# A change to a kernel

A Trainium2 kernel in raw Bass. Each change is traced through the code before it is run; then its result is given, and at the end why.

## The inputs

From the reference program:

~~~python
kernel_name = 'mk_gnn_preln_d1_gnn_r8_3a1a56'
_drawn_inputs = setup_inputs
def setup_inputs(seed: int=0):
    np.random.seed(seed)
    _w = jnp.asarray
    def _rec_inputs():
        import jax
        import jax.numpy as jnp
        _gk = jax.random.key(seed)
        x = -0.0009044 + 1 * jax.random.normal(jax.random.fold_in(_gk, 1), (12500, 32), jnp.float32)
        src = jax.random.randint(jax.random.fold_in(_gk, 2), (400000,), 0, 12500, jnp.int32)
        dst = jax.random.randint(jax.random.fold_in(_gk, 3), (400000,), 0, 12500, jnp.int32)
        _o = jnp.argsort(dst, stable=True)
        src = src[_o]
        dst = dst[_o]
        edge_attr_32 = 0.000196303 + 1.00016 * jax.random.normal(jax.random.fold_in(_gk, 11), (400000, 32), jnp.float32)
        return (x, src, dst, edge_attr_32)
    x, src, dst, edge_attr_32 = _rec_inputs()
    def _L0_gnn_setup():
        import jax, jax.numpy as jnp
        import numpy as np
        N_NODES = 6250
        N_EDGES = 100000
        X_DIM = 32
        E_DIM = 32
        HID = 64
        OUT = 32
        key = jax.random.key(seed)
        ks = jax.random.split(key, 6)
        x = jax.random.normal(ks[0], (N_NODES, X_DIM), dtype=jnp.float32)
        edge_index = jax.random.randint(ks[1], (2, N_EDGES), 0, N_NODES, dtype=jnp.int64)
        edge_attr = jax.random.normal(ks[2], (N_EDGES, E_DIM), dtype=jnp.float32)
        in_dim = 2 * X_DIM + E_DIM
        W1 = jax.random.normal(ks[3], (in_dim, HID), dtype=jnp.float32) * (1.0 / np.sqrt(in_dim))
        b1 = jnp.zeros((HID,), dtype=jnp.float32)
        W2 = jax.random.normal(ks[4], (HID, OUT), dtype=jnp.float32) * (1.0 / np.sqrt(HID))
        b2 = jnp.zeros((OUT,), dtype=jnp.float32)
        return {'x': x, 'edge_index': edge_index, 'edge_attr': edge_attr, 'W1': W1, 'b1': b1, 'W2': W2, 'b2': b2}
    _L0_gnn_all = _L0_gnn_setup()
    _L0_gnn_in = {k: v for k, v in _L0_gnn_all.items() if k in ('W1', 'b1', 'W2', 'b2')}
    del _L0_gnn_all
    return {'x': x, 'src': src, 'dst': dst, 'edge_attr_32': edge_attr_32, 'L0_gnn_W1': _L0_gnn_in['W1'], 'L0_gnn_b1': _L0_gnn_in['b1'], 'L0_gnn_W2': _L0_gnn_in['W2'], 'L0_gnn_b2': _L0_gnn_in['b2']}
def setup_inputs(seed=0):
    import zlib
    import numpy as np
    out = dict(_drawn_inputs(seed))
    spreads = {'L0_gnn_b1': (0.0, 0.1), 'L0_gnn_b2': (0.0, 0.1)}
    factors = {}
    for name, (base, spread) in spreads.items():
        noise = np.random.default_rng([zlib.crc32(name.encode()), seed]).standard_normal(out[name].shape)
        drawn = base * np.exp(spread * noise) if base else spread * noise
        out[name] = jnp.asarray(drawn.astype(out[name].dtype))
    for name, factor in factors.items():
        out[name] = (out[name] * factor).astype(out[name].dtype)
    return out
~~~

## The kernel

This version passes the check below. Parts that the changes do not touch are left out, as marked.

~~~python
from contextlib import ExitStack
import concourse.bass as bass
from concourse import mybir
F32, BF16, I16, I32, U32 = mybir.dt.float32, mybir.dt.bfloat16, mybir.dt.int16, mybir.dt.int32, mybir.dt.uint32
ALU = mybir.AluOpType
ACT = mybir.ActivationFunctionType
AX_X = mybir.AxisListType.X
N, E, F, HID = 12500, 400000, 32, 64
EPS = 1e-5
P = 128
A = 4
LANES = P // A
R = 16
BLK = LANES * R
assert LANES == F == 32
G = -(-E // (A * BLK))
while (E - G * BLK) % (A - 1):
    G += 1
LEN = G * BLK
S = (E - LEN) // (A - 1)
assert 0 < S <= LEN and (A - 1) * S + LEN == E
PN, NJ = 125, 100
assert PN * NJ == N
EP = E // PN
SEARCH = 640
BLOCKS = E // SEARCH
assert BLOCKS * SEARCH == E
HB = 5
NHB = NJ // HB
SLOTS = 4
PAIRS = (G - 1) // 2
assert G % 2 == 1 and PAIRS % 2 == 0
PICKS = 2
PARTS = 3
FOLD = 4
TILES = -(-N // (FOLD * P))
CT = 5
CHUNKS = TILES // CT
FOLD_BITS = FOLD.bit_length() - 1
assert CHUNKS * CT == TILES and N % FOLD == 0 and FOLD == 1 << FOLD_BITS and FOLD * F == P
RING = 2
assert PICKS * CHUNKS % RING == 0
PLACES = ((0, 2, 1), (0, 1, 1), (0, 2, 1), (0, 1, 1))
assert sum(map(sum, PLACES)) == PICKS * CHUNKS and PICKS == 2 and sum(map(sum, PLACES[:2])) == CHUNKS
PAD = 2 * SLOTS * BLK
ZCOL = 1000
ZDMAS = E * F // (P * ZCOL)
CLEARS_IN_FLIGHT, CLEARED_EARLY = 3, 4
assert ZDMAS * P * ZCOL == E * F
D = 16
def wait(eng, sem, v):
    if not isinstance(v, int) or v > 0:
        eng.wait_ge(sem, v)
def over_pairs(eng, first_group, pair):
    first_group()
    for half in range(2):
        pair(half, half, 1)
    with eng.Fori(0, PAIRS // 2 - 1) as i:
        for half in range(2):
            pair(i * 2 + (half + 2), half, i + 2)
def over_groups(eng, step):
    def pair(j, half, turn):
        for m in range(2):
            step(j * 2 + (m + 1), half * 2 + m, turn)
    over_pairs(eng, lambda: step(0, SLOTS - 1, 0), pair)
def before(g, slot, turn):
    return g - 1, (slot - 1) % SLOTS, turn - (slot == 0)
LAST = (G - 1, SLOTS - 1, PAIRS // 2)
def is_first(turn):
    return isinstance(turn, int) and turn == 0
def gathers_by(slot, turn):
    full = slot == SLOTS - 1
    if isinstance(turn, int) and turn <= 1:
        return (turn + full) * (R * D)
    return turn * ((R - PICKS) * D) + (PICKS * D + full * R * D)
def chunk_at(slot, place, m):
    return sum(map(sum, PLACES[:slot])) + sum(PLACES[slot][:place]) + m
def build(nc, x, src, dst, edge_attr, W1, b1, W2, b2, out):
    ctx = ExitStack()
    with ctx:
        def sb(name, shape, dt=F32):
            return ctx.enter_context(nc.sbuf_tensor(name, shape, dt))
        def bank(name):
            return ctx.enter_context(nc.psum_tensor(name, [P, 512], F32))
        def sem(name):
            return ctx.enter_context(nc.semaphore(name))
        src_pad = nc.dram_tensor("src_pad", [E + PAD], I32, kind="Internal").ap()
        h_dram = nc.dram_tensor("h_dram", [N, F], F32, kind="Internal").ap()
        dst_dram = nc.dram_tensor("dst_dram", [BLOCKS, SEARCH], I16, kind="Internal").ap()
        same_dram = nc.dram_tensor("same_dram", [E], BF16, kind="Internal").ap()
        first_rows = nc.dram_tensor("first_rows", [E + N, F], F32, kind="Internal").ap()
        run_max = nc.dram_tensor("run_max", [A * LEN + 1, F], F32, kind="Internal").ap()
        x_sb = sb("x_sb", [PN, NJ, F])
        h_sb = sb("h_sb", [PN, NJ, F])
        work_all = sb("work", [P, 2 * NJ * F])
        work = work_all[0:PN, :]
        table_f = work_all[:, NJ * F:NJ * F + TILES * P].rearrange("p (t f) -> p t f", f=P)
        centred = work[:, 0:NJ * F].rearrange("p (j f) -> p j f", f=F)
        squared = work[:, NJ * F:2 * NJ * F].rearrange("p (j f) -> p j f", f=F)
        out_sb = work[:, 0:NJ * F].rearrange("p (j f) -> p j f", f=F)
        mean = sb("mean", [PN, NJ])
        var = sb("var", [PN, NJ])
        std = sb("std", [PN, NJ])
        rstd = sb("rstd", [PN, NJ])
        node_i = sb("node_i", [PN, NJ], I32)
        node = sb("node", [PN, NJ])
        below_node = sb("below_node", [PN, NJ])
        coarse = sb("coarse", [PN, NJ])
        fine = sb("fine", [PN, NJ])
        ended = sb("ended", [PN, NJ])
        block = sb("block", [PN, NJ])
        first = sb("first", [PN, NJ])
        nxt = sb("nxt", [PN, NJ])
        empty = sb("empty", [PN, NJ])
        tmp = sb("tmp", [PN, NJ])
        scatter_at = sb("scatter_at", [PN, NJ])
        last = sb("last", [PN, NJ])
        gather_at = sb("gather_at", [PN, NJ])
        junk = sb("junk", [PN, 2, SEARCH], I16)
        signs = sb("signs", [PN, 2, BLOCKS], BF16)
        ends_i = sb("ends_i", [1, BLOCKS], I32)
        ends_f = sb("ends_f", [1, BLOCKS])
        ends = sb("ends", [PN, BLOCKS])
        search_ix = sb("search_ix", [PN, 2 * HB], U32)
        scatter_ix = sb("scatter_ix", [PN, 2 * HB], U32)
        scatter_h = sb("scatter_h", [PN, 2, HB, F])
        gather_ix = sb("gather_ix", [PN, 2 * HB], U32)
        gathered_max = sb("gathered_max", [PN, 2, HB, F])
        carry_part = sb("carry_part", [PN, HB, F])
        start_ix = sb("start_ix", [A, 1], U32)
        start_rows = sb("start_rows", [A, F])
        start_i = sb("start_i", [PN, A - 1], I32)
        start_node = sb("start_node", [PN, A - 1])
        at_start = sb("at_start", [PN, A - 1, NJ])
        carry = sb("carry", [PN, A - 1, F])
        dst_i = sb("dst_i", [PN, EP], I32)
        dst_16 = sb("dst_16", [PN, EP], I16)
        before_i = sb("before_i", [PN, 1], I32)
        same = sb("same", [PN, EP], BF16)
        table = sb("table", [P, TILES, PARTS, P], BF16)
        column_i = sb("column_i", [P, TILES], I32)
        column = sb("column", [P, TILES])
        fold = sb("fold", [P, 1])
        ident = sb("ident", [P, P])
        add_fold = sb("add_fold", [P, F])
        pick_i = sb("pick_i", [P, SLOTS, PICKS], I32)
        pick_f = sb("pick_f", [P, SLOTS, PICKS])
        pick_all = sb("pick_all", [P, SLOTS * P], I16)
        pick_column = sb("pick_column", [P, SLOTS * P], I16)
        pick_fold = sb("pick_fold", [P, SLOTS * P], I16)
        onehot = sb("onehot", [P, RING, CT, SLOTS * P], BF16)
        picked_rows = sb("picked_rows", [P, PICKS, SLOTS * P])
        ea_in = sb("ea_in", [P, SLOTS, R, F])
        first_in = sb("first_in", [P, SLOTS, R, F])
        block_rows = [t[0:PN].rearrange("p s r f -> p (s r f)").bitcast(I16)[:, 0:HB * SEARCH].rearrange("p (k e) -> p k e", k=HB)
                      for t in (ea_in, first_in)]
        ones = sb("ones", [1, PN])
        spread = sb("spread", [A, A, F], BF16)
        w1_x = sb("w1_x", [P, 2, 2, HID])
        w1_dst = sb("w1_dst", [P, 2, HID])
        w2_blk = sb("w2_blk", [P, 2, F])
        b1_col = sb("b1_col", [P, 1])
        b2_col = sb("b2_col", [P, 1])
        src_in = sb("src_in", [P, SLOTS, R, F])
        same_in = sb("same_in", [A, SLOTS, BLK], BF16)
        src_ix = sb("src_ix", [P, SLOTS, R], U32)
        x_t = sb("x_t", [P, 2, 2, BLK])
        dst_t = sb("dst_t", [P, 2, BLK])
        hid = sb("hid", [P, 2, 2, BLK])
        zeros = hid[:, :, :, :].rearrange("p b q e -> p (b q e)")[:, 0:ZCOL]
        v_t = sb("v_t", [P, 2, BLK])
        max_t = sb("max_t", [P, 2, BLK])
        max_out = sb("max_out", [P, SLOTS + 1, R, F])
        ps_same = [bank("ps_same0"), bank("ps_same1")]
        ps_hid = [bank("ps_hid0"), bank("ps_hid1")]
        ps_v = bank("ps_v")
        ps_all, ps_rows, ps_pick = bank("ps_all"), bank("ps_rows"), bank("ps_pick")
        ps_ends = [ps_rows, ps_pick]
        x_loaded, dst_loaded, ends_loaded = sem("x_loaded"), sem("dst_loaded"), sem("ends_loaded")
        weights_loaded, starts_loaded = sem("weights_loaded"), sem("starts_loaded")
        h_written, dst_written, same_written = sem("h_written"), sem("dst_written"), sem("same_written")
        rows_cleared = [sem(f"rows_cleared{c}") for c in range(CLEARS_IN_FLIGHT)]
        zero_row_written, start_rows_read, start_rows_written = sem("zero_row_written"), sem("start_rows_read"), sem("start_rows_written")
        next_shifted = sem("next_shifted")
        zeros_made, consts_made, numbers_made = sem("zeros_made"), sem("consts_made"), sem("numbers_made")
        ln_step, std_made, h_made = sem("ln_step"), sem("std_made"), sem("h_made")
        node_ready = sem("node_ready")
        dst_ready, same_made, ends_ready, ends_bcast, ends_copied = sem("dst_ready"), sem("same_made"), sem("ends_ready"), sem("ends_bcast"), sem("ends_copied")
        block_made = sem("block_made")
        coarse_done, search_staged, fine_done = sem("coarse_done"), sem("search_staged"), sem("fine_done")
        blocks_read = [sem("blocks_read0"), sem("blocks_read1")]
        place_step, first_made = sem("place_step"), sem("first_made")
        scatter_staged = sem("scatter_staged")
        scattered = [sem("scattered0"), sem("scattered1")]
        ea_loaded = [sem(f"ea_loaded{s}") for s in ("0", "1", "_first")]
        first_loaded = [sem(f"first_loaded{s}") for s in ("0", "1", "_first")]
        same_loaded = [sem(f"same_loaded{s}") for s in ("0", "1", "_first")]
        ix_loaded = [sem(f"ix_loaded{s}") for s in ("0", "1", "_first")]
        max_stored = [sem(f"max_stored{s}") for s in ("0", "1", "_first")]
        src_gathered = [sem(f"src_gathered{s}") for s in range(SLOTS)]
        gathers_begun, loads_begun = sem("gathers_begun"), sem("loads_begun")
        same_spread, first_turned, ea_turned, src_turned = sem("same_spread"), sem("first_turned"), sem("ea_turned"), sem("src_turned")
        dst_filled = sem("dst_filled")
        hid_summed = [sem("hid_summed0"), sem("hid_summed1")]
        hid_made = [sem("hid_made0"), sem("hid_made1")]
        v_summed, v_copied, max_scanned, max_turned = sem("v_summed"), sem("v_copied"), sem("max_scanned"), sem("max_turned")
        table_padded, table_loaded, table_step, src_padded = sem("table_padded"), sem("table_loaded"), sem("table_step"), sem("src_padded")
        picks_loaded, picks_converted, picks_spread, picks_ready = sem("picks_loaded"), sem("picks_converted"), sem("picks_spread"), sem("picks_ready")
        picks_split, onehot_made, onehot_used = sem("picks_split"), sem("onehot_made"), sem("onehot_used")
        rows_masked, rows_added, pick_placed = sem("rows_masked"), sem("rows_added"), sem("pick_placed")
        carry_loaded, gather_staged, final_step, final_done, out_written = sem("carry_loaded"), sem("gather_staged"), sem("final_step"), sem("final_done"), sem("out_written")
        max_gathered = [sem("max_gathered0"), sem("max_gathered1")]
        def by_group(t):
            return bass.AP(t.tensor, 0, [[S * F, A], [R * F, LANES], [BLK * F, G], [1, R * F]])
        ea_view = by_group(edge_attr)
        first_view = by_group(first_rows)
        src_view = bass.AP(src.tensor, 0, [[S, A], [R, LANES], [BLK, G], [1, R]]).bitcast(U32)
        padded_src_view = bass.AP(src_pad.tensor, 0, [[S, A], [R, LANES], [BLK, G + 2], [1, R]]).bitcast(U32)
        pick_view = bass.AP(src_pad.tensor, R - PICKS, [[S, A], [R, LANES], [BLK, G + 2 * SLOTS], [1, PICKS]])
        same_view = bass.AP(same_dram.tensor, 0, [[S, A], [BLK, G], [1, BLK]])
        max_view = run_max[0:A * LEN, :].rearrange("(a g p r) f -> a p g (r f)", a=A, g=G, p=LANES)
        dst_flat = dst.rearrange("(p e) -> p e", p=PN)
        def chunk(a):
            return slice(a * LANES, (a + 1) * LANES)
        block_ = ctx.enter_context(nc.Block())
        ea_rows = ea_in[:, :, :, :].rearrange("p s r f -> p s (r f)")
        first_rows_in = first_in[:, :, :, :].rearrange("p s r f -> p s (r f)")
        max_rows = max_out[:, :, :, :].rearrange("p s r f -> p s (r f)")
        def all_stored(eng):
            for half in range(2):
                eng.wait_ge(max_stored[half], A * D * PAIRS // 2)
            eng.wait_ge(max_stored[2], A * D)
        def all_cleared(eng):
            for c in range(CLEARS_IN_FLIGHT):
                eng.wait_ge(rows_cleared[c], D * len(range(c, ZDMAS, CLEARS_IN_FLIGHT)))
        def halves(eng, to, fr, sem_):
            cut = PN // 16 * 16
            for lo, hi in ((0, cut), (cut, PN)):
                eng.dma_start(to[lo:hi], fr[lo:hi]).then_inc(sem_, D)
        @block_.sync
        def _(sp):
            cleared = first_rows[0:E, :].rearrange("n f -> (n f)").rearrange("(z p c) -> z p c", p=P, c=ZCOL)
            def clear(z0, z1):
                for z in range(z0, z1):
                    wait(sp, rows_cleared[z % CLEARS_IN_FLIGHT], D * (z // CLEARS_IN_FLIGHT))
                    sp.dma_start(cleared[z], zeros[:, :]).then_inc(rows_cleared[z % CLEARS_IN_FLIGHT], D)
            def load(tile, view, loaded, g, count, which, slot, turned=0):
                for a in range(A):
                    sp.dma_start(tile[chunk((a + turned) % A), slot:slot + count],
                                 view[a, :, bass.ds(g, count), :]).then_inc(loaded[which], D)
            def load_picks(ahead):
                for a in range(A):
                    sp.dma_start(pick_i[chunk(a)], pick_view[a, :, bass.ds(ahead * SLOTS + (SLOTS + 1), SLOTS), :]).then_inc(picks_loaded, D)
            halves(sp, x_sb, x.rearrange("(p j) f -> p j f", p=PN), x_loaded)
            sp.dma_start(ends_i[:, :], dst.rearrange("(o b e) -> o b e", o=1, e=SEARCH)[:, :, SEARCH - 1],
                         allow_slow_non_contiguous=True).then_inc(ends_loaded, D)
            halves(sp, dst_i, dst_flat, dst_loaded)
            sp.dma_start(before_i[1:PN, :], dst_flat[0:PN - 1, EP - 1:EP],
                         allow_slow_non_contiguous=True).then_inc(dst_loaded, D)
            sp.dma_start(start_ix[:, :], bass.AP(dst.tensor, 0, [[S, A], [1, 1]]).bitcast(U32),
# ... lines 261 to 273 left out
            for a in range(2):
                sp.dma_start(w2_blk[a * HID:(a + 1) * HID, a, :], W2).then_inc(weights_loaded, D)
                sp.dma_start(b1_col[a * HID:(a + 1) * HID, :], b1.rearrange("(f o) -> f o", o=1)).then_inc(weights_loaded, D)
            sp.wait_ge(dst_ready, 1)
            halves(sp, dst_dram.rearrange("b e -> (b e)").rearrange("(p e) -> p e", p=PN), dst_16, dst_written)
            clear(0, CLEARED_EARLY)
            sp.wait_ge(h_made, 1)
            halves(sp, h_dram.rearrange("(p j) f -> p j f", p=PN), h_sb, h_written)
            sp.wait_ge(same_made, 3)
            halves(sp, same_dram.rearrange("(p e) -> p e", p=PN), same, same_written)
            sp.wait_ge(h_written, 2 * D)
            sp.wait_ge(table_padded, 1)
# ... lines 286 to 300 left out
            sp.dma_start(nxt[0:PN - 1, NJ - 1:NJ], first[1:PN, 0:1], allow_slow_non_contiguous=True).then_inc(next_shifted, D)
            sp.wait_ge(same_written, 2 * D)
            def load_rows(g, count, which, slot):
                wait(sp, ea_turned, (g - SLOTS + count) * 2)
                sp.sem_inc(loads_begun, 1)
                load(ea_rows, ea_view, ea_loaded, g, count, which, slot, turned=A // 2)
                if isinstance(g, int) and g == 0:
                    for s in scattered:
                        sp.wait_ge(s, D * HB * NHB // 2)
                wait(sp, max_scanned, g - SLOTS + count)
                sp.sem_inc(loads_begun, 1)
                sp.dma_start(same_in[:, slot:slot + count, :], same_view[:, bass.ds(g, count), :]).then_inc(same_loaded[which], D)
                load(first_rows_in, first_view, first_loaded, g, count, which, slot)
            def store(g, count, which, slot):
                sp.wait_ge(max_turned, g + count)
                sp.sem_inc(loads_begun, 1)
                for a in range(A):
                    sp.dma_start(max_view[a, :, bass.ds(g, count), :], max_rows[chunk(a), slot:slot + count, :]).then_inc(max_stored[which], D)
            def load_indices(g, half, turn):
                for slot in (half * 2, half * 2 + 1):
                    sp.wait_ge(src_gathered[slot], gathers_by(slot, turn - 1))
                    sp.sem_inc(loads_begun, 1)
                load(src_ix, padded_src_view, ix_loaded, g, 2, half, half * 2)
            def load_pair(j, half, turn):
                g = j * 2 + 1
                load_rows(g, 2, half, half * 2)
                if not isinstance(j, int):
                    load_indices(g + 2, 1 - half, turn + half)
                    store(g - 4, 2, half, half * 2)
                if half == 1:
                    sp.wait_ge(picks_converted, turn)
                    sp.sem_inc(loads_begun, 1)
                    load_picks(turn)
# ... lines 334 to 339 left out
            sp.dma_start(carry[:, :, :], bass.AP(run_max.tensor, S * F, [[0, PN], [LEN * F, A - 1], [1, F]])).then_inc(carry_loaded, D)
            with sp.Fori(0, NHB // 2) as i:
                sp.wait_ge(final_done, i * 2 + 2)
                cols = bass.ds(i * (2 * HB), 2 * HB)
# ... lines 344 to 347 left out
        def _(pool):
# ... lines 349 to 356 left out
            pool.wait_ge(consts_made, 5)
            pool.iota(column_i[:, :], pattern=[[P, TILES]], base=0, channel_multiplier=1).then_inc(numbers_made, 1)
            pool.affine_select(out=ident[:, :], in_=ident[:, :], compare_op=ALU.not_equal, fill=1.0,
                               base=0, pattern=[[-1, P]], channel_multiplier=1).then_inc(numbers_made, 1)
            pool.affine_select(out=spread[:, :, :], in_=spread[:, :, :], compare_op=ALU.not_equal, fill=1.0,
                               base=0, pattern=[[-1, A], [0, F]], channel_multiplier=1).then_inc(numbers_made, 1)
            def gather_group(g, slot, turn):
                pool.wait_ge(ix_loaded[2 if is_first(turn) else slot // 2], (A * D) * (1 if is_first(turn) else turn))
                wait(pool, src_turned, (g - SLOTS + 1) * 2)
                pool.sem_inc(gathers_begun, 1)
                for r in range(R if isinstance(g, int) else R - PICKS):
                    pool.indirect_dma_start(
                        out=src_in[:, slot, r, :], out_offset=None, in_=h_dram[:, :],
                        in_offset=bass.IndirectOffsetOnAxis(ap=src_ix[:, slot, r:r + 1], axis=0),
                    ).then_inc(src_gathered[slot], D)
            def read_blocks(hb, half):
                pool.wait_ge(search_staged, hb + 1)
                pool.sem_inc(gathers_begun, 1)
                for k in range(HB):
                    pool.indirect_dma_start(
                        out=block_rows[half][:, k, :], out_offset=None, in_=dst_dram[:, :],
                        in_offset=bass.IndirectOffsetOnAxis(ap=search_ix[:, half * HB + k:half * HB + k + 1], axis=0),
                    ).then_inc(blocks_read[half], D)
            pool.wait_ge(dst_written, 2 * D)
            for half in range(2):
                read_blocks(half, half)
# ... lines 383 to 388 left out
            gather_group(2, 1, 1)
            with pool.Fori(1, NHB // 2) as i:
                for half in range(2):
                    read_blocks(i * 2 + half, half)
            gather_group(3, 2, 1)
            pool.wait_ge(start_rows_written, D)
            all_cleared(pool)
            with pool.Fori(0, NHB // 2) as i:
                for half in range(2):
                    pool.wait_ge(scatter_staged, i * 2 + half + 1)
# ... lines 399 to 405 left out
            gather_group(4, 3, 1)
            with pool.Fori(0, PAIRS // 2 - 1) as i:
                for slot in range(SLOTS):
                    gather_group(i * SLOTS + (SLOTS + 1 + slot), slot, i + 2)
            all_stored(pool)
            pool.wait_ge(zero_row_written, D)
            with pool.Fori(0, NHB // 2) as i:
                for half in range(2):
                    pool.wait_ge(gather_staged, i * 2 + half + 1)
# ... lines 415 to 421 left out
        def _(act):
# ... lines 423 to 425 left out
            def count_blocks(j, buf):
                wait(act, coarse_done, j - 1)
                nc.scalar.activation(signs[:, buf, :], ends[:, :], ACT.Sign, bias=below_node[:, bass.ds(j, 1)], scale=-1.0,
                                     accum_out=coarse[:, bass.ds(j, 1)]).then_inc(coarse_done, 1)
# ... lines 430 to 433 left out
            act.wait_ge(dst_loaded, 3 * D)
            nc.scalar.copy(dst_16[:, :], dst_i[:, :]).then_inc(dst_ready, 1)
            act.dma_start(src_pad[0:E].rearrange("(p e) -> p e", p=P), src.rearrange("(p e) -> p e", p=P)).then_inc(src_padded, D)
            act.wait_ge(zeros_made, 1)
            act.dma_start(src_pad[E:E + PAD].rearrange("(p e) -> p e", p=P), zeros[:, 0:PAD // P].bitcast(I32)).then_inc(src_padded, D)
            with act.Fori(1, HB) as i:
                for buf in range(2):
                    count_blocks(i * 2 + buf, buf)
            act.wait_ge(ln_step, 7)
            nc.scalar.activation(std[:, :], var[:, :], ACT.Sqrt).then_inc(std_made, 1)
            with act.Fori(HB, NJ // 2) as i:
                for buf in range(2):
                    count_blocks(i * 2 + buf, buf)
# ... lines 447 to 474 left out
        def _(pe):
# ... lines 476 to 481 left out
            pe.wait_ge(ends_copied, 2)
            pe.wait_ge(table_step, 1 + 2 * FOLD + 2 * PARTS - 1)
            def look_up(slot, turn, place):
                for m in range(0 if is_first(turn) else PLACES[slot][place]):
# ... lines 486 to 489 left out
                    pe.wait_ge(onehot_made, (turn - 1) * (PICKS * CHUNKS) + (n + 1))
                    for t in range(CT):
                        for part in range(PARTS):
                            mm = nc.tensor.matmul(ps_rows[:, :], table[:, c * CT + t, part, :], onehot[:, n % RING, t, :],
                                                  start=(c + t + part == 0),
                                                  stop=(c == CHUNKS - 1 and t == CT - 1 and part == PARTS - 1))
                    mm.then_inc(onehot_used, 1)
            def layer_two(g, slot, turn, ahead=True):
# ... lines 498 to 511 left out
                    pe.wait_ge(picks_converted, turn + (1 - k))
                    wait(pe, picks_ready, batch)
                    for m in range(SLOTS):
                        mm = nc.tensor.matmul(ps_all[:, m * P:(m + 1) * P], pick_f[:, m, k:k + 1].broadcast_to([P, P]), ident[:, :],
                                              start=True, stop=True)
                    mm.then_inc(picks_spread, 1)
            def step(g, slot, turn):
                par = (slot + 1) % 2
                which, landed = (2, 1) if is_first(turn) else (slot // 2, turn)
                pe.wait_ge(same_loaded[which], landed * D)
                wait(pe, max_scanned, g - 1)
                nc.tensor.matmul(ps_same[par][:, :], spread[:, :, :].rearrange("k a f -> k (a f)"), same_in[:, slot, :],
                                 start=True, stop=True).then_inc(same_spread, 1)
                if not is_first(turn):
                    layer_two(*before(g, slot, turn))
                pe.wait_ge(dst_filled, g + 1)
                for q in range(2):
                    wait(pe, hid_made[q], g)
                    rows = slice(q * 2 * F, (q + 1) * 2 * F)
                    nc.tensor.matmul(ps_hid[q][:, :], w1_dst[rows, :, :].rearrange("k a h -> k (a h)"), dst_t[rows, par, :],
                                     start=True, stop=False)
                if slot == 0 and not isinstance(g, int):
                    pe.wait_ge(rows_masked, turn * 2 - 2)
                    for k in range(PICKS):
                        for a in range(A):
                            mm = nc.tensor.matmul(ps_pick[chunk(a), k * SLOTS * LANES:(k + 1) * SLOTS * LANES], add_fold[:, :],
                                                  picked_rows[:, k, :].rearrange("k (m a l) -> k m a l", m=SLOTS, a=A)[:, :, a, :],
                                                  start=True, stop=True)
                    mm.then_inc(rows_added, 1)
                look_up(slot, turn, 0)
                pe.wait_ge(ea_turned, 2 * g + 2)
                if not isinstance(g, int):
                    pe.wait_ge(pick_placed, (g - SLOTS) * 2)
                pe.wait_ge(src_turned, 2 * g + 2)
                for q in range(2):
                    nc.tensor.matmul(ps_hid[q][:, :], w1_x[:, q, :, :].rearrange("k a h -> k (a h)"), x_t[:, par, q, :],
                                     start=False, stop=True).then_inc(hid_summed[q], 1)
            over_groups(pe, step)
            layer_two(*LAST, ahead=False)
        @block_.vector
        def _(dve):
            V = nc.vector
            dve.wait_ge(ends_loaded, D)
            V.tensor_copy(ends_f[:, :], ends_i[:, :]).then_inc(ends_ready, 1)
            dve.wait_ge(numbers_made, 5)
            V.tensor_copy(node[:, :], node_i[:, :]).then_inc(node_ready, 1)
            dve.wait_ge(node_ready, 1)
            V.tensor_scalar(below_node[:, :], node[:, :], -0.5, None, ALU.add).then_inc(node_ready, 1)
            def stage_search(hb, half):
                cols = bass.ds(hb * HB, HB)
                dve.wait_ge(coarse_done, hb * HB + HB)
                V.tensor_scalar(ended[:, cols], coarse[:, cols], 0.5, BLOCKS / 2, ALU.mult, ALU.add).then_inc(block_made, 1)
                dve.wait_ge(block_made, hb + 1)
                V.tensor_scalar(search_ix[:, half * HB:(half + 1) * HB], ended[:, cols], float(BLOCKS - 1), None, ALU.min).then_inc(search_staged, 1)
            dve.wait_ge(x_loaded, 2 * D)
            V.tensor_reduce(mean[:, :], x_sb[:, :, :], AX_X, ALU.add).then_inc(ln_step, 1)
            dve.wait_ge(ln_step, 1)
            V.tensor_scalar(mean[:, :], mean[:, :], 1.0 / F, None, ALU.mult).then_inc(ln_step, 1)
            dve.wait_ge(ln_step, 2)
            V.tensor_tensor(centred, x_sb[:, :, :], mean[:, :].unsqueeze(2).broadcast_to([PN, NJ, F]), ALU.subtract).then_inc(ln_step, 1)
            dve.wait_ge(ln_step, 3)
            V.tensor_tensor(squared, centred, centred, ALU.mult).then_inc(ln_step, 1)
            dve.wait_ge(ln_step, 4)
            V.tensor_reduce(var[:, :], squared, AX_X, ALU.add).then_inc(ln_step, 1)
            dve.wait_ge(ln_step, 5)
            V.tensor_scalar(var[:, :], var[:, :], 1.0 / F, EPS, ALU.mult, ALU.add).then_inc(ln_step, 2)
            stage_search(0, 0)
            stage_search(1, 1)
            dve.wait_ge(std_made, 1)
            V.reciprocal(rstd[:, :], std[:, :]).then_inc(ln_step, 1)
            dve.wait_ge(ln_step, 8)
            V.scalar_tensor_tensor(out=h_sb[:, :, :], in0=centred, scalar=0.0,
                                   in1=rstd[:, :].unsqueeze(2).broadcast_to([PN, NJ, F]),
                                   op0=ALU.max, op1=ALU.mult).then_inc(h_made, 1)
            V.memset(table_f[:, TILES - 1, :], 0.0).then_inc(table_padded, 1)
            dve.wait_ge(dst_loaded, 3 * D)
            V.memset(before_i[0:1, :], -1).then_inc(same_made, 1)
            V.tensor_tensor(same[:, 1:EP], dst_i[:, 1:EP], dst_i[:, 0:EP - 1], ALU.is_equal).then_inc(same_made, 1)
            dve.wait_ge(same_made, 1)
            V.tensor_tensor(same[:, 0:1], dst_i[:, 0:1], before_i[:, :], ALU.is_equal).then_inc(same_made, 1)
            V.tensor_copy(column[:, :], column_i[:, :]).then_inc(table_step, 1)
            for q in range(FOLD):
                V.memset(fold[q * F:(q + 1) * F, :], float(q)).then_inc(table_step, 1)
                V.tensor_copy(add_fold[q * F:(q + 1) * F, :], ident[q * F:(q + 1) * F, q * F:(q + 1) * F]).then_inc(table_step, 1)
            dve.wait_ge(table_loaded, 2 * D)
            for part in range(PARTS):
                V.tensor_copy(table[:, :, part, :], table_f).then_inc(table_step, 1)
                dve.wait_ge(table_step, 2 + 2 * FOLD + 2 * part)
                if part < PARTS - 1:
                    V.tensor_tensor(table_f, table_f, table[:, :, part, :], ALU.subtract).then_inc(table_step, 1)
                    dve.wait_ge(table_step, 3 + 2 * FOLD + 2 * part)
            def count_below(hb, half, landed):
                dve.wait_ge(blocks_read[half], landed)
                for k in range(HB):
                    col = bass.ds(hb * HB + k, 1)
                    if k >= 2:
                        dve.wait_ge(fine_done, hb * HB + (k - 1))
                    V.tensor_scalar(junk[:, k % 2, :], block_rows[half][:, k, :], node[:, col], None, ALU.is_lt, ALU.add,
                                    accum_out=fine[:, col]).then_inc(fine_done, 1)
                dve.wait_ge(fine_done, hb * HB + HB)
            with dve.Fori(0, NHB // 2 - 1) as i:
                for half in range(2):
                    count_below(i * 2 + half, half, i * (D * HB) + D * HB)
                    stage_search(i * 2 + (half + 2), half)
            for half in range(2):
                count_below(NHB - 2 + half, half, D * HB * NHB // 2)
            V.tensor_scalar(block[:, :], ended[:, :], float(BLOCKS - 1), None, ALU.min).then_inc(block_made, 1)
            dve.wait_ge(block_made, NHB + 1)
            V.scalar_tensor_tensor(out=first[:, :], in0=block[:, :], scalar=float(SEARCH), in1=fine[:, :],
                                   op0=ALU.mult, op1=ALU.add).then_inc(first_made, 1)
            V.memset(nxt[:, NJ - 1:NJ], float(E)).then_inc(first_made, 1)
            dve.wait_ge(first_made, 2)
            V.tensor_copy(nxt[:, 0:NJ - 1], first[:, 1:NJ]).then_inc(first_made, 1)
            dve.wait_ge(first_made, 3)
            dve.wait_ge(next_shifted, D)
            V.tensor_tensor(empty[:, :], first[:, :], nxt[:, :], ALU.is_equal).then_inc(place_step, 1)
            V.scalar_tensor_tensor(out=tmp[:, :], in0=node[:, :], scalar=float(E), in1=first[:, :],
                                   op0=ALU.add, op1=ALU.subtract).then_inc(place_step, 1)
            dve.wait_ge(place_step, 2)
            V.tensor_tensor(tmp[:, :], tmp[:, :], empty[:, :], ALU.mult).then_inc(place_step, 1)
            dve.wait_ge(place_step, 3)
            V.tensor_tensor(scatter_at[:, :], tmp[:, :], first[:, :], ALU.add).then_inc(place_step, 1)
            dve.wait_ge(place_step, 4)
            def stage_scatter(hb, half, landed):
                if landed is not None:
                    dve.wait_ge(scattered[half], landed)
                V.tensor_copy(scatter_ix[:, half * HB:(half + 1) * HB], scatter_at[:, bass.ds(hb * HB, HB)]).then_inc(place_step, 1)
                V.tensor_copy(scatter_h[:, half, :, :], h_sb[:, bass.ds(hb * HB, HB), :]).then_inc(scatter_staged, 1)
            stage_scatter(0, 0, None)
            stage_scatter(1, 1, None)
            with dve.Fori(1, NHB // 2) as i:
                for half in range(2):
                    stage_scatter(i * 2 + half, half, i * (D * HB))
            base = 4 + NHB
            dve.wait_ge(place_step, base)
            V.tensor_scalar(last[:, :], nxt[:, :], -1.0, None, ALU.add).then_inc(place_step, 1)
            dve.wait_ge(place_step, base + 1)
            V.tensor_copy(gather_at[:, :], last[:, :]).then_inc(place_step, 1)
            dve.wait_ge(place_step, base + 2)
            for a in range(1, A):
                V.tensor_scalar(tmp[:, :], last[:, :], float(a * S), float(LEN - S), ALU.is_ge, ALU.mult).then_inc(place_step, 1)
                dve.wait_ge(place_step, base + 1 + 2 * a)
                V.tensor_tensor(gather_at[:, :], gather_at[:, :], tmp[:, :], ALU.add).then_inc(place_step, 1)
                dve.wait_ge(place_step, base + 2 + 2 * a)
            base += 2 * A
            V.tensor_scalar(tmp[:, :], gather_at[:, :], -1.0, float(A * LEN), ALU.mult, ALU.add).then_inc(place_step, 1)
            dve.wait_ge(place_step, base + 1)
            V.tensor_tensor(tmp[:, :], tmp[:, :], empty[:, :], ALU.mult).then_inc(place_step, 1)
            dve.wait_ge(place_step, base + 2)
            V.tensor_tensor(gather_at[:, :], gather_at[:, :], tmp[:, :], ALU.add).then_inc(place_step, 1)
            dve.wait_ge(starts_loaded, 2 * D)
            V.tensor_copy(start_node[:, :], start_i[:, :]).then_inc(place_step, 1)
            dve.wait_ge(place_step, base + 4)
            for a in range(A - 1):
                V.tensor_scalar(at_start[:, a, :], node[:, :], start_node[:, a:a + 1], None, ALU.is_equal).then_inc(place_step, 1)
            base += 4 + A - 1
            dve.wait_ge(place_step, base)
            def by_rows(t):
                return t.rearrange("p (l r) -> p r l", r=R)
            def compare(slot, turn, place):
                for m in range(0 if is_first(turn) else PLACES[slot][place]):
                    n = chunk_at(slot, place, m)
                    k, c = n // CHUNKS, n % CHUNKS
                    if c == 0:
                        batch = turn * 2 - (2 - k)
                        dve.wait_ge(picks_ready, batch + 1)
                        wait(dve, rows_masked, batch)
                        V.tensor_scalar(pick_column[:, :], pick_all[:, :], FOLD_BITS, None, ALU.logical_shift_right).then_inc(picks_split, 1)
                        V.tensor_scalar(pick_fold[:, :], pick_all[:, :], FOLD - 1, None, ALU.bitwise_and).then_inc(picks_split, 1)
                        dve.wait_ge(picks_split, batch * 2 + 2)
                    wait(dve, onehot_used, (turn - 1) * (PICKS * CHUNKS) + (n + 1 - RING))
                    for t in range(CT):
                        compared = V.tensor_scalar(onehot[:, n % RING, t, :], pick_column[:, :], column[:, c * CT + t:c * CT + t + 1],
                                                   None, ALU.is_equal)
                    compared.then_inc(onehot_made, 1)
            def mask_rows(batch, k):
                dve.wait_ge(onehot_used, batch * CHUNKS + CHUNKS)
                V.scalar_tensor_tensor(out=picked_rows[:, k, :], in0=pick_fold[:, :], scalar=fold[:, 0:1], in1=ps_rows[:, :],
                                       op0=ALU.is_equal, op1=ALU.mult).then_inc(rows_masked, 1)
            def find_max(g, slot, turn, ahead=True):
                par = (slot + 1) % 2
                if ahead:
                    compare(slot, turn, 2)
                dve.wait_ge(v_copied, g + 1)
                wait(dve, max_turned, g - 1)
                V.tensor_tensor_scan(max_t[:, par, :], ps_same[par][:, :], v_t[:, par, :],
                                     0.0 if isinstance(g, int) and g == 0 else max_t[:, 1 - par, BLK - 1:BLK],
                                     ALU.mult, ALU.max).then_inc(max_scanned, 1)
                dve.wait_ge(max_scanned, g + 1)
                V.transpose(max_out[:, SLOTS if is_first(turn) else slot, :, :], by_rows(max_t[:, par, :])).then_inc(max_turned, 1)
            def step(g, slot, turn):
                par = (slot + 1) % 2
                which, landed = (2, 1) if is_first(turn) else (slot // 2, turn)
                wait(dve, hid_summed[1], g - 1)
                dve.wait_ge(src_gathered[slot], gathers_by(slot, turn))
                turned = R if isinstance(g, int) else R - PICKS
                for q in range(2):
                    half = slice(q * P // 2, (q + 1) * P // 2)
                    V.transpose(by_rows(x_t[half, par, q, :])[:, 0:turned, :], src_in[half, slot, 0:turned, :]).then_inc(src_turned, 1)
                dve.wait_ge(ea_loaded[which], landed * (A * D))
                for q in range(2):
                    half = slice((1 - q) * P // 2, (2 - q) * P // 2)
                    V.transpose(by_rows(x_t[half, par, q, :]), ea_in[half, slot, :, :]).then_inc(ea_turned, 1)
                dve.wait_ge(first_loaded[which], landed * (A * D))
                V.transpose(by_rows(dst_t[:, par, :]), first_in[:, slot, :, :]).then_inc(first_turned, 1)
                dve.wait_ge(first_turned, g + 1)
                dve.wait_ge(same_spread, g + 1)
                V.tensor_tensor_scan(dst_t[:, par, :], ps_same[par][:, :], dst_t[:, par, :],
                                     0.0 if isinstance(g, int) and g == 0 else dst_t[:, 1 - par, BLK - 1:BLK],
                                     ALU.mult, ALU.max).then_inc(dst_filled, 1)
                if not is_first(turn):
                    find_max(*before(g, slot, turn))
                if slot == 0 and not isinstance(g, int):
                    mask_rows(turn * 2 - 3, 1)
                if slot == 2 and not is_first(turn):
                    wait(dve, rows_added, turn - 1)
                    mask_rows(turn * 2 - 2, 0)
                compare(slot, turn, 0)
                compare(slot, turn, 1)
                if not is_first(turn):
                    wait(dve, max_stored[slot // 2], (turn - 1) * (A * D))
                dve.wait_ge(hid_summed[1], g + 1)
                wait(dve, v_summed, g - 1)
                V.tensor_scalar(hid[:, par, 1, :], ps_hid[1][:, :], b1_col[:, 0:1], 0.0, ALU.add, ALU.max).then_inc(hid_made[1], 1)
            dve.wait_ge(weights_loaded, D * (4 * A + 4))
            over_groups(dve, step)
            find_max(*LAST, ahead=False)
            def stage_gather(hb, half):
                V.tensor_copy(gather_ix[:, half * HB:(half + 1) * HB], gather_at[:, bass.ds(hb * HB, HB)]).then_inc(gather_staged, 1)
            STEPS = 2 * A
            def finish(hb, half, landed):
                cols = bass.ds(hb * HB, HB)
                got = gathered_max[:, half, :, :]
                dve.wait_ge(max_gathered[half], landed)
                n = 0
                for a in range(A - 1):
                    V.tensor_tensor(carry_part[:, :, :], at_start[:, a, cols].unsqueeze(2).broadcast_to([PN, HB, F]),
                                    carry[:, a, :].unsqueeze(1).broadcast_to([PN, HB, F]), ALU.mult).then_inc(final_step, 1)
                    n += 1
                    dve.wait_ge(final_step, hb * (STEPS - 1) + n)
                    V.tensor_tensor(got, got, carry_part[:, :, :], ALU.max).then_inc(final_step, 1)
                    n += 1
                    dve.wait_ge(final_step, hb * (STEPS - 1) + n)
                V.tensor_tensor(got, got, h_sb[:, cols, :], ALU.max).then_inc(final_step, 1)
                n += 1
                dve.wait_ge(final_step, hb * (STEPS - 1) + n)
                V.tensor_tensor(out_sb[:, cols, :], got, x_sb[:, cols, :], ALU.add).then_inc(final_done, 1)
                dve.wait_ge(final_done, hb + 1)
            stage_gather(0, 0)
            stage_gather(1, 1)
            dve.wait_ge(carry_loaded, D)
            with dve.Fori(0, NHB // 2 - 1) as i:
                for half in range(2):
                    finish(i * 2 + half, half, i * (D * HB) + D * HB)
                    stage_gather(i * 2 + (half + 2), half)
            for half in range(2):
                finish(NHB - 2 + half, half, D * HB * NHB // 2)
_INS = ['x', 'src', 'dst', 'edge_attr_32', 'L0_gnn_W1', 'L0_gnn_b1', 'L0_gnn_W2', 'L0_gnn_b2']
_OUTS = [((N, F), 'float32')]
def kernel(**inputs):
    import numpy as _np
    import concourse.bacc as _bacc
    from concourse import mybir as _mybir
    from concourse.bass_utils import run_bass_kernel_spmd as _run
    nc = _bacc.Bacc("TRN2", target_bir_lowering=False, num_devices=1)
    arrays, args = {}, []
    for name in _INS:
        a = _np.ascontiguousarray(inputs[name])
        arrays[f"in_{name}_dram"] = a
        args.append(nc.dram_tensor(f"in_{name}_dram", a.shape, _mybir.dt.from_np(a.dtype), kind="ExternalInput").ap())
    for i, (shape, dtype) in enumerate(_OUTS):
        dt = _mybir.dt.from_np(_np.dtype(dtype))
        args.append(nc.dram_tensor(f"out_{i}_dram", shape, dt, kind="ExternalOutput").ap())
    build(nc, *args)
    r = _run(nc, [arrays], core_ids=[0])
    got = tuple(r.results[0][f"out_{i}_dram"] for i in range(len(_OUTS)))
    return got[0]
~~~

## The check

Each version is built for the chip and then run in the instruction-level simulator with its race detector on. The run must end, and the outputs must be finite and agree with the reference within bounds. A version can fail by a data race, a semaphore race, a deadlock, NaN or inf, wrong values, a read of memory that it has not written, or a refusal by the build. The simulator fills memory that was never written with NaN and refuses most reads of bytes that still belong to an earlier tile.

## Change 1, to the kernel above

~~~diff
--- before.py
+++ after.py
@@ -2,6 +2,7 @@
 import concourse.bass as bass
 from concourse import mybir
 F32, BF16, I16, I32, U32 = mybir.dt.float32, mybir.dt.bfloat16, mybir.dt.int16, mybir.dt.int32, mybir.dt.uint32
+F32R = mybir.dt.float32r
 ALU = mybir.AluOpType
 ACT = mybir.ActivationFunctionType
 AX_X = mybir.AxisListType.X
@@ -31,7 +32,7 @@
 PAIRS = (G - 1) // 2
 assert G % 2 == 1 and PAIRS % 2 == 0
 PICKS = 2
-PARTS = 3
+PARTS = 2
 FOLD = 4
 TILES = -(-N // (FOLD * P))
 CT = 5
@@ -133,11 +134,12 @@
         start_node = sb("start_node", [PN, A - 1])
         at_start = sb("at_start", [PN, A - 1, NJ])
         carry = sb("carry", [PN, A - 1, F])
-        dst_i = sb("dst_i", [PN, EP], I32)
-        dst_16 = sb("dst_16", [PN, EP], I16)
         before_i = sb("before_i", [PN, 1], I32)
-        same = sb("same", [PN, EP], BF16)
-        table = sb("table", [P, TILES, PARTS, P], BF16)
+        with nc.sbuf_tensor("dst_i", [PN, EP], I32) as dst_i, nc.sbuf_tensor("dst_16", [PN, EP], I16) as dst_16, \
+                nc.sbuf_tensor("same", [PN, EP], BF16) as same:
+            pass
+        onehot = sb("onehot", [P, RING, CT, SLOTS * P], F32R)
+        table = sb("table", [P, TILES, PARTS, P], F32R)
         column_i = sb("column_i", [P, TILES], I32)
         column = sb("column", [P, TILES])
         fold = sb("fold", [P, 1])
@@ -148,7 +150,6 @@
         pick_all = sb("pick_all", [P, SLOTS * P], I16)
         pick_column = sb("pick_column", [P, SLOTS * P], I16)
         pick_fold = sb("pick_fold", [P, SLOTS * P], I16)
-        onehot = sb("onehot", [P, RING, CT, SLOTS * P], BF16)
         picked_rows = sb("picked_rows", [P, PICKS, SLOTS * P])
         ea_in = sb("ea_in", [P, SLOTS, R, F])
         first_in = sb("first_in", [P, SLOTS, R, F])
@@ -733,6 +734,9 @@
                 dve.wait_ge(hid_summed[1], g + 1)
                 wait(dve, v_summed, g - 1)
                 V.tensor_scalar(hid[:, par, 1, :], ps_hid[1][:, :], b1_col[:, 0:1], 0.0, ALU.add, ALU.max).then_inc(hid_made[1], 1)
+            dve.wait_ge(dst_ready, 1)
+            dve.wait_ge(dst_written, 2 * D)
+            dve.wait_ge(same_written, 2 * D)
             dve.wait_ge(weights_loaded, D * (4 * A + 4))
             over_groups(dve, step)
             find_max(*LAST, ahead=False)
~~~

### Trace

1. The diff, hunk by hunk.
 - It adds the name `F32R`.
 - `PARTS` goes from 3 to 2. This touches the shape of `table`, the `table_step` counts, and the matmul loop in `look_up`.
 - `dst_i`, `dst_16` and `same` are allocated inside a `with` that closes at once. `onehot` moves up and becomes F32R, followed by `table` as F32R.
 - The old `onehot` line is removed.
 - Three waits are added on the Vector queue before `over_groups(dve, step)`: `dst_ready`, `dst_written` and `same_written`.

2. Space. Before, per partition: `dst_i` 3200*4 = 12800, `dst_16` 6400, `same` 6400, `table` 25*3*128*2 = 19200, `onehot` 2*5*512*2 = 10240, which is 55040 in all. After, the three early buffers are released, `onehot` takes 2*5*512*4 = 20480 and `table` takes 25*2*128*4 = 25600, so the live sum is 46080. The total shrinks by 8960 bytes, so space is no issue.

3. Addresses. Let B be the address where `dst_i` starts. `dst_i` covers [B, B+12800), `dst_16` [B+12800, B+19200) and `same` [B+19200, B+25600). Leaving the `with` frees all three, and the next allocations start again at B. `onehot` covers [B, B+20480) and `table` [B+20480, B+46080). So `onehot` lies over `dst_i`, `dst_16` and the first 1280 bytes of `same`. The first 5120 bytes of `table` lie over the other 5120 bytes of `same`. In `table`, one t takes 2*128*4 = 1024 bytes, so the overlap is t = 0..4, both parts. All 125 partitions of `same` are involved.

4. `onehot` over the early buffers. The first write of `onehot` is in `compare`, inside `over_groups`, which starts after the new waits.
 - `dst_i` is read by ScalarE in `nc.scalar.copy(dst_16[:, :], dst_i[:, :]).then_inc(dst_ready, 1)`, and the wait on `dst_ready` 1 covers it.
 - `dst_16` is read by two DMAs, each adding 16 to `dst_written`. The full 32 is waited for.
 - `same` is read by two DMAs into `same_dram`, and `same_written` 32 is waited for.
 - The Vector reads of `dst_i` come before `same_made` reaches 3. The sync queue waits for that before the `same` store, so `same_written` 32 also follows them.
 This overlap is closed by the three added lines.

5. Do the new waits hang? `dst_written` and `same_written` come from stores on the sync queue that depend on `dst_ready` and `same_made` 3. Both arrive from earlier Vector or ScalarE instructions. Other engines also wait on these semaphores, but nothing clears them. No cycle appears.

6. `table_step` with PARTS = 2. The column copy gives 1 and the fold loop 8, so 9. The copy of part 0 gives 10, and the wait is 2+8+0 = 10. The subtraction gives 11, and the wait is 3+8 = 11. The copy of part 1 gives 12, and the wait is 2+8+2 = 12. The tensor queue waits for 1+8+4-1 = 12. All counts agree.

7. The matmuls. `look_up` has `start=(c + t + part == 0)` and stop at part 1, t 4, c 4, so each chain of 50 matmuls opens and closes once. Both operands are F32R, 128 columns stationary and 512 moving, with fp32 output of 512*4 = 2048 bytes, one bank. The writers, `V.tensor_copy(table[...])` and `V.tensor_scalar(onehot[...])`, give F32R outputs under the same type, so the rounding happens at the producer. The one-hot 0 and 1 are exact, and the table is split into a rounded part plus the rounded remainder. Whatever the mantissa of the format, two parts of an fp32 value should leave a small error. The Trainium skill does not give the mantissa width of float32r. No refusal or wrong value is visible here.

8. `table` over `same`. When is `table` first written? By `V.tensor_copy(table[:, :, part, :], table_f)` with part 0, after `dve.wait_ge(table_loaded, 2 * D)`. This comes long before `over_groups`, so the added waits do not protect it. Is the last reader of `same` finished by then? That reader is `halves(sp, same_dram..., same, same_written)`, two DMAs that read all 6400 bytes of each partition.

9. The chain that lets the Vector copy run, on the sync queue:
 - wait `same_made` 3;
 - issue the two `same` stores;
 - wait `h_written` 32, which counts the earlier h stores only;
 - wait `table_padded` 1, a Vector memset issued before the `same` computation;
 - the loads that raise `table_loaded`, in the left-out lines 286 to 300.
 None of the printed waits here is on `same_written`. The printed `sp.wait_ge(same_written, 2 * D)` comes only after the `next_shifted` transfer. That one needs `first`, computed after the table loop on the Vector queue, so it is too late. A wait hidden in 286 to 300 would make the printed one redundant; none is assumed.

10. Does queue position order it? The table loads are issued on the same queue after the `same` stores. The Trainium skill (the page "DMA: Bandwidth & Descriptors") says that nothing orders DMAs across the 16 engines and that the ordering an author has is the completion semaphore. It does say that within one queue of one engine a later completion implies an earlier descriptor has finished reading. But each DMA spreads over its own choice of engines: the 13-partition tail of `same` uses 13, and the table load's split is not printed. `table_loaded` at 32 is therefore not a completion of the `same` stores, and a detector that goes by semaphores finds no path from those reads to the copy.

11. The conflicting bytes, concretely. The copy of part 0 writes t = 0..4, 512 bytes at each 1024-byte step, over `same` elements 640 to 3199. The DMA may still be reading these. Part 1 fills the other 512-byte pieces. In the passing code `table` had its own bytes, so the ordering was never needed.

12. The other direction. Vector writes to `same` precede the table copies on the same engine and are covered through `same_made` 3, the sync queue and `table_loaded`. That pair is ordered; only the DMA read against the Vector write remains open.

13. Weighing. The counts, space, operand types and the `onehot` overlap hold. The first fault is the 5120-byte overlap of `table` with `same`: the waits protecting the reuse stand before `over_groups`, while `table` is filled much earlier. The forecast is a data race between the `same` store and the first `table` copy. The remaining doubt lies in the unseen lines 286 to 300 and in whether same-queue DMA order is credited.

Verdict before the run: it fails with a data race (chance of passing: 20 in 100).

### Result

The version failed with a data race.

~~~text
RaceCondition: Single-core race (core 0)
WRITE(table) without proper synchronization with prior op READ(same) that updates same_written to 16, but this WRITE only waited on same_written >= 0. The prior op is SDMA packets on HWDGE queue of SP (qSPDynamicHW) engines 0,1,2,3,4,5,6,7,8,9,10,11,12,13,14,15 (#44 on engine 0).
Prior Instruction I-102 :  SP DMACopy wait:S[same_made]>=3 out=[dt.bfloat16@same_dram_set:[[3200, 112], [1, 3200]]] in=[dt.bfloat16@same_set:[[3200, 112], [1, 3200]]] queue=qSPDynamicHW mode=Copy oob_is_err=True cce_op=AluOpType.bypass single_packet=False ant_dge_precooked=True  update:S[same_written]+=16
Current Instruction I-2076 : DVE TensorCopy wait:S[table_loaded]>=32 out=[dt.float32r@table_set:[[6400, 128], [256, 25], [1, 128]]] in=[dt.float32@work_set+3200:[[6400, 128], [1, 3200]]]  update:S[table_step]++1
~~~

## Trying a fix

Steps 8 to 11 found this fault. The message pairs the first store half of `same` (I-102, 112 partitions, raising `same_written` to 16) with the first `table` copy (I-2076), which waits for `table_loaded` 32 but sees `same_written` at 0. The full 32 must be awaited before that copy.

~~~diff
--- before.py
+++ after.py
@@ -595,4 +595,5 @@
                 V.memset(fold[q * F:(q + 1) * F, :], float(q)).then_inc(table_step, 1)
                 V.tensor_copy(add_fold[q * F:(q + 1) * F, :], ident[q * F:(q + 1) * F, q * F:(q + 1) * F]).then_inc(table_step, 1)
+            dve.wait_ge(same_written, 2 * D)
             dve.wait_ge(table_loaded, 2 * D)
             for part in range(PARTS):
@@ -737,5 +738,4 @@
             dve.wait_ge(dst_ready, 1)
             dve.wait_ge(dst_written, 2 * D)
-            dve.wait_ge(same_written, 2 * D)
             dve.wait_ge(weights_loaded, D * (4 * A + 4))
             over_groups(dve, step)
~~~

Both store halves raise `same_written` by 16, so 32 means that no read of `same` is open when `table` is first written. The stores need only `same_made` 3 and earlier work, so the moved wait closes no cycle; it still precedes every `onehot` write on the same queue, so dropping it later loses nothing. No count or address changes. The remaining risk is what the race hid: the rounding of float32r operands or the error of two parts. Chance of passing: 84 in 100.

The patched version passed the check.

The run confirms that `same_written` at 32 before the first `table` copy closes the race, and that float32r operands and two parts stay within the bounds; the patched version was not run on a chip. This cures the fault and keeps the whole change. The `table` copies can no longer overlap the `same` stores. No run tested the waits on `dst_ready` and `dst_written` alone. The same wait could also be tried on the sync queue, after `sp.wait_ge(table_padded, 1)` and before the table loads; that was not run, and those loads are in left-out lines.

## Why change 1 failed

The deciding rule, that the write must be ordered after the read's completion by a semaphore wait, direct or through another queue, is what the message reports as broken. The Trainium skill (the page "DMA: Bandwidth & Descriptors") likewise makes the completion semaphore the author's ordering. Before the change `table` and `same` had separate bytes, so this copy needed no such wait.

Harm on a chip is unclear. The table loads are likely on the same queue (their lines are left out), and there a later packet's write comes after an earlier packet's read. If they use all 16 engines, the store's reads would be over.

The trace in hindsight. The deciding steps that hold are 3, 8 and 9; step 6's counts of 10, 11 and 12 recount correctly, as do the 50 matmuls of step 7.

The result settles step 9's doubt about the left-out lines 286 to 300 and, for this pair, step 10's doubt about queue order: the checker sees `same_written` >= 0 at the write and credits no queue order between these two instructions. Step 7 argued that two parts suffice whatever the mantissa width, which is too general; the patched version's pass shows only that they suffice here, in the simulator. Step 10 left the table load's engine split open, and it stays open for a chip.

To carry over. When SBUF tensors are released early so that others reuse their bytes, compute the address ranges and find the first write of every new tensor that overlaps. For each old tensor, its last uses must be ordered before the first new write on its bytes: for `same` that is the `table` copy and not only the `onehot` write, while the wait on `dst_written` may stay later, since only `onehot` lies over `dst_16`.
